# A change to a kernel

A Trainium2 kernel in raw Bass. Each change is traced through the code before it is run; then its result is given, and at the end why.

## The inputs

The reference program's inputs, by name, type and shape:

~~~text
r_dense_features: float32 [1024, 13]
r_sparse_features: int32 [1024, 7]
L0_rec_tokenizers: int32 [10000]
L0_rec_emb_tables: float32 [7, 10000, 64]
L0_rec_dw1: float32 [13, 64]
L0_rec_db1: float32 [64]
L0_rec_dw2: float32 [64, 32]
L0_rec_db2: float32 [32]
L0_rec_sw1: float32 [7, 64, 64]
L0_rec_sb1: float32 [7, 64]
L0_rec_sw2: float32 [7, 64, 32]
L0_rec_sb2: float32 [7, 32]
L0_rec_pw1: float32 [65536, 512]
L0_rec_pb1: float32 [512]
L0_rec_pw2: float32 [512, 1]
L0_rec_pb2: float32 [1]
~~~

## The kernel

This version passes the check below. Parts that the changes do not touch are left out, as marked.

~~~python
from contextlib import ExitStack
import concourse.bass as bass
from concourse import mybir
ALU = mybir.AluOpType
ACT = mybir.ActivationFunctionType
AX_X = mybir.AxisListType.X
F32 = mybir.dt.float32
F32R = mybir.dt.float32r
I32 = mybir.dt.int32
U32 = mybir.dt.uint32
P = 128
def rec_kernel(nc, dense, sparse, tokens, emb, dw1, db1, dw2, db2, sw1, sb1, sw2, sb2, pw1, pb1, pw2, pb2, out):
    B, D_DENSE = dense.shape
    F, CARD, E = emb.shape
    S_OUT = sw2.shape[2]
    C = (F + 1) * S_OUT
    N_HID = pw1.shape[1]
    BT = B // P
    HALF = 512
    NH = B // HALF
    NT = N_HID // P
    N_PAIRS = (F - 1) // 2
    D_PAD = 32
    K_DENSE = D_DENSE + 1
    assert E == sw1.shape[2] == dw1.shape[1] and 2 * E == P and C == 2 * P and dw2.shape[1] == S_OUT == 32
    assert NT * NH == 8 and BT * P == B and BT == 8 and D_DENSE < D_PAD
    INNER, BLOCK, GROUP, SQUARES, PAIRS = "inner", "block", "group", "squares", "pairs"
    ROUNDS = [(INNER, 0, 0, 1), (BLOCK, 32, 0, 4), (INNER, 0, 1, 1)]
    for z in range(1, C // 64):
        ROUNDS += [(BLOCK, 32, z, 4)] + [(INNER, 0, 2 * z + k, 1) for k in range(2 if z < 3 else 0)]
    for k in range(4):
        ROUNDS += [(GROUP, 64, k, 8)]
    for k in range(4):
        ROUNDS += [(GROUP, 128, k, 16)] + [(INNER, 0, 6 + k, 1)] * (k < 2)
    ROUNDS += [(GROUP, 8, 0, 4), (GROUP, 4, 0, 2), (GROUP, 2, 0, 1), (SQUARES, 0, 0, 1), (PAIRS, 1, 0, 1)]
    STEP_ROUND = [r for r, (_, _, _, n) in enumerate(ROUNDS) for _ in range(n)]
    FIRST = [STEP_ROUND.index(r) for r in range(len(ROUNDS))]
    STEPS = len(STEP_ROUND)
    LAST = STEPS - 1
    SQUARE_STEP = LAST - 1
    assert STEPS == 129 and ROUNDS[STEP_ROUND[SQUARE_STEP]][0] == SQUARES
    TOWER_STEPS = (3, 9, 14)
    SPARE = 6
    PARKED_STEPS = (30, 40)
    HEAD_STEP = 60
    FEATURES_NEEDED = {2: (1,), 3: (2,), 6: (3,), 9: (4,), 10: (0,)}
    W_RING = 4
    CHUNK = 1000
    N_CHUNKS = CARD // CHUNK
    TOK_P = 80
    Q = BT * F
    assert CARD % CHUNK == 0 and CARD % TOK_P == 0
    def buffer_of(r):
        return 0 if r == 0 else (r - 1) % 3
    def tile_at(h, j):
        return 4 * (j % 2) + 2 * h + j // 2
    with ExitStack() as ctx:
        def sb(name, shape, dt=F32):
            return ctx.enter_context(nc.sbuf_tensor(name, shape, dt))
        def sem(name):
            return ctx.enter_context(nc.semaphore(name))
        c_dram = nc.dram_tensor("features_dram", (C, B), F32, kind="Internal")
        psum = ctx.enter_context(nc.psum_tensor("psum", [P, 8, HALF], F32))
        query = sb("query", [P, BT, F], I32)
        query_hi = sb("query_hi", [P, BT, F], I32)
        query_lo = sb("query_lo", [P, BT, F], I32)
        query_hi_f = sb("query_hi_f", [P, Q])
        query_lo_f = sb("query_lo_f", [P, Q])
        valid = sb("valid", [P, BT, F])
        found = sb("found", [P, BT, F])
        table_start = sb("table_start", [P, BT, F], I32)
        row = sb("row", [P, BT, F], U32)
        tok = sb("tok", [TOK_P, CARD // TOK_P], I32)
        tok_want = sb("tok_want", [TOK_P, CARD // TOK_P], I32)
# ... lines 75 to 82 left out
        still = sb("still", [P, 2 * P], F32R)
        dense_raw = sb("dense_raw", [P, BT, D_DENSE])
        dense_in = sb("dense_in", [P, BT, D_PAD])
        dense_t = sb("dense_t", [P, 2, P])
        hidden_d = sb("hidden_d", [P, HALF])
        w1_d = sb("w1_d", [P, E])
        w2_d = sb("w2_d", [P, S_OUT])
        w2_lane_d = sb("w2_lane_d", [P, 4, P])
        bias_d = sb("bias_d", [P, 4])
        bias_lane_first = sb("bias_lane_first", [P, 1])
        first_in = sb("first_in", [P, BT, E])
        first_t = sb("first_t", [P, HALF])
        first_hid = hidden_d
        w1_first = sb("w1_first", [P, P])
        w2_first = sb("w2_first", [P, S_OUT])
        w2_lane_first = sb("w2_lane_first", [P, P])
        bias1_first = sb("bias1_first", [P, 1])
        tower_in = sb("tower_in", [P, BT, 2 * N_PAIRS, E])
        w1 = sb("w1", [P, N_PAIRS, E])
        w2 = sb("w2", [P, NH, N_PAIRS, S_OUT])
        bias1 = sb("bias1", [P, NH, N_PAIRS])
        bias2 = sb("bias2", [P, N_PAIRS])
        tower_in_t = sb("tower_in_t", [P, N_PAIRS, B])
        hidden = sb("hidden", [P, NT, B])
        feat = sb("feat", [2 * S_OUT, N_PAIRS, B])
        tok_hi = hidden[:, 0, 0:CHUNK].bitcast(I32)
        tok_lo = hidden[:, 1, 0:CHUNK].bitcast(I32)
# ... lines 110 to 112 left out
        rank_i = tower_in_t[:, 1, 0:CHUNK].bitcast(I32)
        rows = sb("rows", [P, 3, 2, B])
        prod = sb("prod", [P, 2, 2, B])
        x_head = sb("x_head", [P, 2, 2, B], F32R)
        x_tail = sb("x_tail", [P, 2, 2, B], F32R)
        w_ij = sb("w_ij", [P, W_RING, 2, N_HID])
        w_ji = sb("w_ji", [P, W_RING, 2, N_HID])
        w_head = sb("w_head", [P, 2, 2, N_HID], F32R)
        w_tail = sb("w_tail", [P, 2, 2, N_HID], F32R)
        head_b1 = hidden[:, 3, 0:N_HID]
        head_w2 = hidden[:, 3, N_HID:2 * N_HID]
        head_b2 = sb("head_b2", [P, 1])
        bias_row = sb("bias_row", [P, N_HID])
        parked = sb("parked", [P, N_PAIRS, NH, HALF])
        bias_src = parked[:, 0, 1, 0:S_OUT]
# ... lines 128 to 148 left out
        bias_row_loaded = sem("bias_row_loaded")
# ... lines 150 to 167 left out
        first_settled = sem("first_settled")
        first_gathered = sem("first_gathered")
        gathered = [sem(f"gathered_{p}") for p in range(N_PAIRS)]
        dense_transposed = sem("dense_transposed")
# ... lines 172 to 175 left out
        seed_done = sem("seed_done")
        lane_ready = sem("lane_ready")
        lower0_ready = sem("lower0_ready")
        lower1_ready = sem("lower1_ready")
# ... lines 180 to 197 left out
        feat_stored = [sem(f"feat_stored_{n}") for n in range(2 + N_PAIRS)]
        rows_loaded = [sem(f"rows_loaded_{b}") for b in range(3)]
        lower_spread = sem("lower_spread")
        early_w_loaded = [sem(f"early_w_loaded_{u}") for u in range(2)]
# ... lines 202 to 204 left out
        w_summed = sem("w_summed")
        prod_ready = sem("prod_ready")
        w_head_ready = sem("w_head_ready")
        x_head_ready = sem("x_head_ready")
        w_tail_ready = sem("w_tail_ready")
        x_tail_ready = sem("x_tail_ready")
        steps_done = sem("steps_done")
        bank_done = sem("bank_done")
        bank_closed = sem("bank_closed")
        bank_parked = sem("bank_parked")
        bank_summed = sem("bank_summed")
        bias_parked = sem("bias_parked")
        logits_done = sem("logits_done")
        result_ready = sem("result_ready")
        result_stored = sem("result_stored")
        def w_dmas(s):
            kind = ROUNDS[STEP_ROUND[s]][0]
            return {INNER: 4, SQUARES: 2, PAIRS: 2}.get(kind, 3)
        def w_count(s):
            return 16 * sum(w_dmas(n) for n in range(s % W_RING, s + 1, W_RING) if n > 0)
        def row_dmas(r):
            kind, m, _k, _n = ROUNDS[r]
            if r < 2:
                return 0
            if kind in (SQUARES, PAIRS):
                return 2
            return 2 if kind in (INNER, BLOCK) or m == 128 else 5
        def row_count(r):
            return 16 * sum(row_dmas(n) for n in range(r + 1) if buffer_of(n) == buffer_of(r))
        def has_sum(s):
            return ROUNDS[STEP_ROUND[s]][0] != SQUARES
        def sum_count(s):
            return sum(has_sum(n) for n in range(s + 1))
        def has_spread(s):
            return ROUNDS[STEP_ROUND[s]][0] in (INNER, BLOCK, GROUP)
        def spread_count(s):
            return sum(has_spread(n) for n in range(1, s + 1))
        def lower_at(s):
            r = STEP_ROUND[s]
            kind, m, k, n = ROUNDS[r]
            first = {BLOCK: 0, GROUP: k * 2 * n}.get(kind, 0)
            return first + 2 * (s - FIRST[r])
        def lanes(kind, m, upper, lower):
            if kind == BLOCK:
                return [[upper, 32], [8 * lower, 4]]
            by_group = [2 * m * (upper + lower), P // m]
            return [[upper, m], by_group] if m >= 64 else [by_group, [upper, m]]
        def w_rows(first, pattern, width=1):
            return bass.AP(pw1.tensor, first * N_HID, [[s * N_HID, n] for s, n in pattern] + [[1, width * N_HID]])
        def inner_rows(k, u, to):
            base = k * 32 * (C + 1)
            if to is w_ij:
                return w_rows(base + 8 * u * C + 16, [[1, 16], [C, 8]])
            return w_rows(base + 16 * C + 8 * u, [[C, 16], [1, 8]])
        def load_first_weights(eng, u, to):
            eng.dma_start(to[:, 0, u, :], inner_rows(0, u, to)).then_inc(early_w_loaded[u], 16)
        def load_weights(eng, s):
            kind, m, k, _n = ROUNDS[STEP_ROUND[s]]
            slot = s % W_RING
            loaded = w_loaded[slot]
            if kind == INNER:
                for u in range(2):
                    eng.dma_start(w_ij[:, slot, u, :], inner_rows(k, u, w_ij)).then_inc(loaded, 16)
                    eng.dma_start(w_ji[:, slot, u, :], inner_rows(k, u, w_ji)).then_inc(loaded, 16)
                return
            if kind == SQUARES:
                for u in range(2):
                    eng.dma_start(w_ij[:, slot, u, :], w_rows(u * P * (C + 1), [[C + 1, P]])).then_inc(loaded, 16)
                return
            t, tiles = lower_at(s), 1 if kind == PAIRS else 2
            origin = k * 64 * (C + 1) if kind == BLOCK else 0
            shape = GROUP if kind == PAIRS else kind
            for u in range(tiles):
                eng.dma_start(w_ij[:, slot, u, :], w_rows(origin + (t + u) * C + m, lanes(shape, m, 1, C))
                              ).then_inc(loaded, 16)
            eng.dma_start(w_ji[:, slot, 0:tiles, :].rearrange("p u n -> p (u n)"),
                          w_rows(origin + m * C + t, lanes(shape, m, C, 1), tiles)).then_inc(loaded, 16)
        def feat_rows(first, pattern):
            return bass.AP(c_dram, first * B, [[s * B, n] for s, n in pattern] + [[1, B]])
        def load_rows(eng, r):
            kind, m, k, _n = ROUNDS[r]
            b = buffer_of(r)
            if kind == INNER:
                eng.dma_start(rows[:, b, 0, :], feat_rows(32 * k + 16, [[1, 16], [0, 8]])).then_inc(rows_loaded[b], 16)
                eng.dma_start(rows[:, b, 1, :], feat_rows(32 * k, [[0, 4], [1, 32]])).then_inc(rows_loaded[b], 16)
            elif kind == SQUARES:
                for u in range(2):
                    eng.dma_start(rows[:, b, u, :], feat_rows(P * u, [[1, P]])).then_inc(rows_loaded[b], 16)
            elif kind == PAIRS:
                for u in range(2):
                    eng.dma_start(rows[:, b, u, :], feat_rows(1 - u, [[2, P]])).then_inc(rows_loaded[b], 16)
            else:
                first = k * 64 if kind == BLOCK else 0
                eng.dma_start(rows[:, b, 0, :], feat_rows(first + m, lanes(kind, m, 1, 0))).then_inc(rows_loaded[b], 16)
                if kind == BLOCK or m == 128:
                    eng.dma_start(rows[:, b, 1, :], feat_rows(first if kind == BLOCK else k * 32, [[0, 4], [1, 32]])
                                  ).then_inc(rows_loaded[b], 16)
                    return
                for q in range(4):
                    if m == 64:
                        lower = feat_rows(k * 16, [[1, 16], [128, 2]])
                    else:
                        lower = feat_rows(64 * q, [[2 * m, 32 // m], [1, m]])
                    eng.dma_start(rows[32 * q:32 * q + 32, b, 1, :], lower).then_inc(rows_loaded[b], 16)
        def spread_mask(s, u):
            kind, m, _k, _n = ROUNDS[STEP_ROUND[s]]
            t = 2 * (s - FIRST[STEP_ROUND[s]]) + u
            if kind == INNER:
                return [8 * u + lane % 8 for lane in range(32)]
            if kind == BLOCK:
                return [8 * (lane % 4) + t for lane in range(32)]
            if m == 128:
                return [t] * 32
            if m == 64:
                return [2 * t + lane % 2 for lane in range(32)]
            return [lane // m * m + t for lane in range(32)]
        END_ORDER = [6, 7, 4, 5, 0, 1, 2, 3]
        QUARTERS = [(0, 0), (0, 1), (1, 0), (1, 1)]
        def cols(h):
            return slice(h * HALF, (h + 1) * HALF)
        def tower_bank(h):
            return SPARE + h
        block = ctx.enter_context(nc.Block())
        @block.sync
        def _(sp):
            sp.dma_start(dense_raw[:], dense.rearrange("(p t) d -> p t d", t=BT)).then_inc(dense_loaded, 16)
            sp.dma_start(w1_d[0:D_DENSE, :], dw1).then_inc(w1_d_loaded, 16)
            sp.dma_start(w2_d[:], bass.AP(dw2.tensor, 0, [[0, NH], [S_OUT, E], [1, S_OUT]])).then_inc(w2_d_loaded, 16)
            load_first_weights(sp, 0, w_ij)
            sp.dma_start(tok[:], tokens.rearrange("(p n) -> p n", p=TOK_P)).then_inc(tok_loaded, 16)
            load_first_weights(sp, 1, w_ij)
            sp.dma_start(bias_row[0:P:32, :], bass.AP(pb1.tensor, 0, [[0, P // 32], [1, N_HID]])
                         ).then_inc(bias_row_loaded, 16)
            sp.wait_ge(first_zeroed, 1)
            for h in range(NH):
                at = slice(E * h, E * h + E)
                sp.dma_start(w1_first[at, at], sw1[0]).then_inc(first_loaded, 16)
                sp.dma_start(w2_first[at, :], sw2[0]).then_inc(first_loaded, 16)
            load_weights(sp, 1)
            with nc.allow_non_contiguous_dma(reason="a few hundred values"):
                for h in range(NH):
                    sp.dma_start(bias1_first[E * h:E * h + E, :], sb1[0:1].rearrange("f h -> h f")
                                 ).then_inc(first_loaded, 16)
                sp.dma_start(bias_lane_first[:], bass.AP(sb2.tensor, 0, [[1, S_OUT], [0, P // S_OUT], [1, 1]])
                             ).then_inc(first_loaded, 16)
            for s in range(2, W_RING):
                load_weights(sp, s)
            for side in range(2):
                at = slice(E * side, E * side + E)
                sp.dma_start(w1[at, :, :], sw1[1 + side:F:2].rearrange("f e h -> e f h")).then_inc(pairs_loaded, 16)
                for h in range(NH):
                    sp.dma_start(w2[at, h, :, :], sw2[1 + (side + h) % 2:F:2].rearrange("f h o -> h f o")
                                 ).then_inc(pairs_loaded, 16)
            with nc.allow_non_contiguous_dma(reason="a few hundred values"):
                for side in range(2):
                    at = slice(E * side, E * side + E)
                    for h in range(NH):
                        sp.dma_start(bias1[at, h, :], sb1[1 + (side + h) % 2:F:2].rearrange("f h -> h f")
                                     ).then_inc(pairs_loaded, 16)
                    sp.dma_start(bias2[at, :], bass.AP(sb2.tensor, S_OUT, [[1, 2 * S_OUT], [2 * S_OUT, N_PAIRS]])
                                 ).then_inc(pairs_loaded, 16)
            for s in range(W_RING, STEPS):
                sp.wait_ge(w_tail_ready, s + 1 - W_RING)
                load_weights(sp, s)
                if s == HEAD_STEP:
                    for to, values in ((head_b1, pb1), (head_w2, pw2)):
                        sp.dma_start(to, bass.AP(values.tensor, 0, [[0, P], [1, N_HID]])).then_inc(head_loaded, 16)
                    sp.dma_start(head_b2[:], bass.AP(pb2.tensor, 0, [[0, P], [1, 1]])).then_inc(head_loaded, 16)
                late = FIRST[3] + 1
                r = {late - 1: None, late: 3}.get(s, STEP_ROUND[s] if s == FIRST[STEP_ROUND[s]] else None)
                if r is None:
                    continue
                for n in FEATURES_NEEDED.get(r, ()):
                    sp.wait_ge(feat_stored[n], 16)
                if r >= 4:
                    sp.wait_ge(prod_ready, FIRST[r - 2])
                load_rows(sp, r)
                if r in (3, 6, 9):
                    sp.wait_ge(rows_loaded[buffer_of(r)], row_count(r))
            sp.wait_ge(result_ready, 1)
            sp.dma_start(out.rearrange("(p t) -> p t", t=BT), result[:]).then_inc(result_stored, 16)
            sp.wait_ge(result_stored, 16)
        @block.gpsimd
        def _(pool):
            nc.gpsimd.memset(ident[:], 0.0).then_inc(ident_ready, 1)
            pool.wait_ge(ident_ready, 1)
            nc.gpsimd.affine_select(out=ident[:], in_=ident[:], compare_op=ALU.not_equal, fill=1.0, base=0,
                                    pattern=[[-1, P]], channel_multiplier=1).then_inc(ident_ready, 1)
            nc.gpsimd.iota(table_start[:], [[0, BT], [CARD, F]], base=0, channel_multiplier=0
                           ).then_inc(pool_consts, 1)
            nc.gpsimd.iota(tok_want[:], [[1, CARD // TOK_P]], base=0, channel_multiplier=CARD // TOK_P
                           ).then_inc(pool_consts, 1)
            pool.wait_ge(pool_consts, 2)
            pool.wait_ge(w1_d_loaded, 16)
            pool.wait_ge(bias1_d_loaded, 16)
            for q in range(1, 4):
                if q > 1:
                    pool.wait_ge(w1_d_copied, q - 1)
                nc.gpsimd.tensor_copy(w1_d[32 * q:32 * q + D_DENSE, :], w1_d[0:D_DENSE, :]).then_inc(w1_d_copied, 1)
            emb_rows = emb.rearrange("f c e -> (f c) e")
            def gather_first(done):
                for j in range(BT // NH):
                    for h in range(NH):
                        t = tile_at(h, j)
                        pool.indirect_dma_start(
                            out=first_in[:, 2 * j + h, :], out_offset=None, in_=emb_rows,
                            in_offset=bass.IndirectOffsetOnAxis(ap=row[:, t, 0:1], axis=0),
                        ).then_inc(done, 16)
            pool.wait_ge(rows_ready, 1)
            gather_first(first_gathered)
            pool.wait_ge(bad_ready, 1)
            bad = pool.value_load(bad_count[0:1, 0:1], min_val=0, max_val=CARD)
            with pool.If(bad > 0):
                nc.gpsimd.iota(rank_i, [[-1, CHUNK]], base=CARD, channel_multiplier=0).then_inc(rank_ready, 1)
                pool.wait_ge(rank_ready, 1)
                with pool.Fori(0, N_CHUNKS) as ch:
                    chunk = bass.AP(tokens.tensor, ch * CHUNK, [[0, P], [1, CHUNK]])
                    pool.dma_start(tok_all, chunk).then_inc(chunk_loaded, 16)
                    pool.wait_ge(chunk_used, ch + 1)
                pool.wait_ge(rows_fixed, 1)
                gather_first(first_again)
                pool.wait_ge(first_again, BT * 16)
            pool.sem_inc(first_settled, 1)
            for f in range(1, F):
                for t in range(BT):
                    pool.indirect_dma_start(
                        out=tower_in[:, t, f - 1, :], out_offset=None, in_=emb_rows,
                        in_offset=bass.IndirectOffsetOnAxis(ap=row[:, t, f:f + 1], axis=0),
                    ).then_inc(gathered[(f - 1) // 2], 16)
        @block.scalar
        def _(act):
            act.dma_start(query[:], sparse.rearrange("(p t) f -> p t f", t=BT)).then_inc(query_loaded, 16)
            act.dma_start(w1_d[D_DENSE:P:D_PAD, :], bass.AP(db1.tensor, 0, [[0, P // D_PAD], [1, E]])
                          ).then_inc(bias1_d_loaded, 16)
            act.wait_ge(ones_ready, 1)
            nc.scalar.activation(sigmoid_warm[:], ones[0:1, :], ACT.Sigmoid)
            act.dma_start(bias_src[0:P:32, :], bass.AP(db2.tensor, 0, [[0, P // 32], [1, S_OUT]])
                          ).then_inc(bias_src_loaded, 16)
            for u in range(2):
# ... lines 444 to 446 left out
            def split_weights(s):
                if s >= 2:
                    act.wait_ge(steps_done, s - 1)
                if has_sum(s):
                    act.wait_ge(w_summed, sum_count(s))
                else:
                    act.wait_ge(w_loaded[s % W_RING], w_count(s))
                tiles = 1 if s == LAST else 2
                nc.scalar.copy(w_head[:, s % 2, 0:tiles, :], w_ij[:, s % W_RING, 0:tiles, :]).then_inc(w_head_ready, 1)
            def split_products(s):
                act.wait_ge(prod_ready, s + 1)
                tiles = 1 if s == LAST else 2
                nc.scalar.copy(x_head[:, s % 2, 0:tiles, :], prod[:, s % 2, 0:tiles, :]).then_inc(x_head_ready, 1)
            def lower_lanes(u, h, bank):
                act.wait_ge(seed_done, 2 * NH * u + h + 1)
                nc.scalar.activation(prod[:, 0, u, cols(h)], psum[:, bank, :], ACT.Identity, bias=bias_d[:, u:u + 1]
                                     ).then_inc(lower1_ready if u else lower0_ready, 1)
            def lower_rows(h):
                act.wait_ge(seed_done, 3 * NH + h + 1)
                nc.scalar.activation(rows[:, 0, 1, cols(h)], psum[:, 4 + h, :], ACT.Identity, bias=bias_d[:, 3:4]
                                     ).then_inc(lane_ready, 1)
            def early_heads(n):
                u, h = QUARTERS[n]
                if n < 3:
                    act.wait_ge(early_prod, n + 1)
                else:
                    act.wait_ge(prod_ready, 1)
                ins = nc.scalar.copy(x_head[:, 0, u, cols(h)], prod[:, 0, u, cols(h)])
                if n < 3:
                    ins.then_inc(early_head, 1)
                else:
                    ins.then_inc(x_head_ready, 1)
# ... lines 479 to 491 left out
            lower_rows(1)
            act.wait_ge(lane_ready, NH)
            act.dma_start(feat_rows(0, [[1, S_OUT]]), rows[0:S_OUT, 0, 1, :]).then_inc(feat_stored[0], 16)
            act.wait_ge(first_loaded, 7 * 16)
            nc.scalar.copy(w2_lane_first[:].rearrange("p (r q) -> p r q", r=S_OUT),
                           w2_first[:].unsqueeze(2).to_broadcast([P, S_OUT, P // S_OUT])).then_inc(w2_first_ready, 1)
            act.wait_ge(first_done, 1)
            nc.scalar.copy(first_t[:], psum[:, 6, :]).then_inc(first_t_ready, 1)
# ... lines 500 to 502 left out
            for h in range(NH):
                act.wait_ge(first_done, 3 + h)
                nc.scalar.activation(rows[:, 0, 0, cols(h)], psum[:, 6 + h, :], ACT.Identity,
                                     bias=bias_lane_first[:]).then_inc(first_lane_ready, 1)
            split_weights(1)
            act.wait_ge(first_prod, 1)
            nc.scalar.copy(x_head[:, 1, :, cols(0)], prod[:, 1, :, cols(0)]).then_inc(first_head, 1)
            act.wait_ge(prod_ready, 2)
            nc.scalar.copy(x_head[:, 1, :, cols(1)], prod[:, 1, :, cols(1)]).then_inc(x_head_ready, 1)
            act.wait_ge(first_lane_ready, NH)
            act.dma_start(feat_rows(S_OUT, [[1, S_OUT]]), rows[0:P:4, 0, 0, :]).then_inc(feat_stored[1], 16)
            def tower_inputs(p):
                for h in range(NH):
                    act.wait_ge(transposed, NH * p + h + 1)
                    nc.scalar.copy(tower_in_t[:, p, cols(h)], psum[:, tower_bank(h), :]).then_inc(in_t_ready, 1)
            def tower_hidden(p):
                act.wait_ge(pairs_loaded, 12 * 16)
                for h in range(NH):
                    act.wait_ge(layer1_done, 4 * p + 2 * h + 2)
                    nc.scalar.activation(hidden[:, p, cols(h)], psum[:, tower_bank(h), :], ACT.Relu,
                                         bias=bias1[:, h, p:p + 1]).then_inc(hidden_ready, 1)
            def tower_features(p):
                for h in range(NH):
                    act.wait_ge(layer2_done, 4 * p + 2 * h + 2)
                    at = slice(2 * S_OUT * h, 2 * S_OUT * h + 2 * S_OUT)
                    nc.scalar.activation(feat[:, p, cols(h)], psum[at, tower_bank(h), :], ACT.Identity,
                                         bias=bias2[at, p:p + 1]).then_inc(feat_ready, 1)
                act.wait_ge(feat_ready, NH * (p + 1))
                act.dma_start(feat_rows(64 * (p + 1), [[1, 64]]), feat[:, p, :]).then_inc(feat_stored[2 + p], 16)
            for s in range(2, STEPS):
                p = TOWER_STEPS.index(s - 1) if s - 1 in TOWER_STEPS else None
                if p is not None:
                    for n in range(NH):
                        act.wait_ge(bank_closed, NH * p + n + 1)
                        nc.scalar.copy(parked[:, p, n, :], psum[:, SPARE + n, :]).then_inc(bank_parked, 1)
                split_weights(s)
                if p is not None:
                    tower_inputs(p)
                split_products(s)
                if p is not None:
                    tower_hidden(p)
                    tower_features(p)
            act.wait_ge(head_loaded, 48)
            act.wait_ge(logits_done, BT)
            nc.scalar.activation(result[:], logits[:], ACT.Sigmoid, bias=head_b2[:]).then_inc(result_ready, 1)
        @block.vector
        def _(dve):
            chain = [0]
            def link(ins):
                chain[0] += 1
                ins.then_inc(dve_step, 1)
                dve.wait_ge(dve_step, chain[0])
            v = nc.vector
            def upper_product(n):
                u, h = QUARTERS[n]
                dve.wait_ge(seed_done, NH + h + 1)
                if u:
                    dve.wait_ge(lower1_ready, h + 1)
                else:
                    dve.wait_ge(lower0_dve if h else lower0_ready, 1)
                v.scalar_tensor_tensor(out=prod[:, 0, u, cols(h)], in0=psum[:, 6 + h, :], scalar=bias_d[:, 2:3],
                                       in1=prod[:, 0, u, cols(h)], op0=ALU.add, op1=ALU.mult
                                       ).then_inc(early_prod if n < 3 else prod_ready, 1)
            def early_sum(u):
                dve.wait_ge(early_w_loaded[u], 2 * 16)
                v.tensor_tensor(w_ij[:, 0, u, :], w_ij[:, 0, u, :], w_ji[:, 0, u, :], ALU.add
                                ).then_inc(w_summed if u else early_w_sum, 1)
# ... lines 570 to 577 left out
            dve.wait_ge(query_loaded, 16)
            link(v.tensor_scalar(valid[:], query[:], 0.0, None, ALU.is_ge))
            link(v.scalar_tensor_tensor(out=valid[:], in0=query[:], scalar=float(CARD - 1), in1=valid[:],
                                        op0=ALU.is_le, op1=ALU.mult))
# ... lines 582 to 593 left out
            v.tensor_copy(bias_line[64:65].rearrange("p (a r) -> p a r", r=8),
                          bias_src[64:65, 16:32].unsqueeze(2).to_broadcast([1, 16, 8])).then_inc(bias_src_ready, 1)
            v.tensor_copy(bias_line[96:97].rearrange("p (a r) -> p a r", r=S_OUT),
                          bias_src[96:97].unsqueeze(1).to_broadcast([1, P // S_OUT, S_OUT])).then_inc(bias_src_ready, 1)
            dve.wait_ge(w2_d_loaded, 16)
            v.tensor_copy(w2_lane_d[:, 0, :].rearrange("p (q r) -> p q r", r=8),
# ... lines 600 to 602 left out
            dve.wait_ge(dense_layer1, 4)
            v.tensor_scalar(hidden_d[:, 2 * P:HALF], psum[:, 3, 0:2 * P], 0.0, None, ALU.max
                            ).then_inc(hidden_d_ready, 1)
            dve.wait_ge(bias_d_done, 1)
            v.tensor_copy(bias_d[:], psum[:, 4, 0:4]).then_inc(bias_d_ready, 1)
            v.tensor_copy(w2_lane_d[:, 1, :].rearrange("p (q r) -> p q r", r=8),
                          w2_d[:, 8:16].unsqueeze(1).to_broadcast([P, P // 8, 8])).then_inc(w2_lane_ready, 1)
            v.tensor_copy(w2_lane_d[:, 3, :].rearrange("p (q r) -> p q r", r=S_OUT),
                          w2_d[:].unsqueeze(1).to_broadcast([P, P // S_OUT, S_OUT])).then_inc(w2_lane_ready, 1)
            def sum_weights(s):
                tiles = 1 if s == LAST else 2
                slot = s % W_RING
                flat = "p u n -> p (u n)"
                dve.wait_ge(w_loaded[slot], w_count(s))
                v.tensor_tensor(w_ij[:, slot, 0:tiles].rearrange(flat), w_ij[:, slot, 0:tiles].rearrange(flat),
                                w_ji[:, slot, 0:tiles].rearrange(flat), ALU.add).then_inc(w_summed, 1)
            def weight_tails(s):
                tiles = 1 if s == LAST else 2
                dve.wait_ge(w_head_ready, s + 1)
                v.tensor_tensor(w_tail[:, s % 2, 0:tiles, :], w_ij[:, s % W_RING, 0:tiles, :],
                                w_head[:, s % 2, 0:tiles, :].bitcast(F32), ALU.subtract).then_inc(w_tail_ready, 1)
            def product_tails(s):
                tiles = 1 if s == LAST else 2
                dve.wait_ge(x_head_ready, s + 1)
                v.tensor_tensor(x_tail[:, s % 2, 0:tiles, :], prod[:, s % 2, 0:tiles, :],
                                x_head[:, s % 2, 0:tiles, :].bitcast(F32), ALU.subtract).then_inc(x_tail_ready, 1)
            def spread_lower(s):
                r = STEP_ROUND[s]
                b = buffer_of(r)
                if s >= 2:
                    dve.wait_ge(x_tail_ready, s - 1)
                if r >= 2:
                    dve.wait_ge(rows_loaded[b], row_count(r))
                if not has_spread(s):
                    return
                for u in range(2):
                    ins = v.stream_shuffle(prod[:, s % 2, u, :], rows[:, b, 1, :], spread_mask(s, u))
                ins.then_inc(lower_spread, 1)
            def multiply(s):
                kind = ROUNDS[STEP_ROUND[s]][0]
                b = buffer_of(STEP_ROUND[s])
                if kind == SQUARES:
                    ins = v.tensor_tensor(prod[:, s % 2], rows[:, b], rows[:, b], ALU.mult)
                elif kind == PAIRS:
                    ins = v.tensor_tensor(prod[:, s % 2, 0, :], rows[:, b, 0, :], rows[:, b, 1, :], ALU.mult)
                else:
                    dve.wait_ge(lower_spread, spread_count(s))
                    ins = v.tensor_tensor(prod[:, s % 2], prod[:, s % 2],
                                          rows[:, b, 0:1, :].to_broadcast([P, 2, B]), ALU.mult)
                ins.then_inc(prod_ready, 1)
            def early_tails(n):
                u, h = QUARTERS[n]
                if n < 3:
                    dve.wait_ge(early_head, n + 1)
                else:
                    dve.wait_ge(x_head_ready, 1)
                ins = v.tensor_tensor(x_tail[:, 0, u, cols(h)], prod[:, 0, u, cols(h)],
                                      x_head[:, 0, u, cols(h)].bitcast(F32), ALU.subtract)
                if n < 3:
                    ins.then_inc(early_tail, 1)
                else:
                    ins.then_inc(x_tail_ready, 1)
            def add_parked(p):
                for n in range(NH):
                    dve.wait_ge(bank_parked, NH * p + n + 1)
                    link(v.tensor_tensor(parked[:, 0, n, :], parked[:, 0, n, :], parked[:, p, n, :], ALU.add))
# ... lines 669 to 693 left out
            sum_weights(1)
            dve.wait_ge(lane_ready, NH)
            spread_lower(1)
            dve.wait_ge(bad_ready, 1)
            bad = dve.value_load(bad_count[0:1, 0:1], min_val=0, max_val=CARD)
            with dve.If(bad > 0):
                gen = [0]
                def glink(ins):
                    gen[0] += 1
                    ins.then_inc(gen_step, 1)
                    dve.wait_ge(gen_step, gen[0])
# ... lines 705 to 712 left out
                with dve.Fori(0, N_CHUNKS) as ch:
# ... lines 714 to 730 left out
                    dve.wait_ge(gen_step, ch * per_chunk + (before + per_chunk - 1))
                    v.tensor_scalar(rank, rank, -float(CHUNK), None, ALU.add).then_inc(gen_step, 1)
                    dve.wait_ge(gen_step, ch * per_chunk + (before + per_chunk))
                    dve.sem_inc(chunk_used, 1)
                end = before + per_chunk * N_CHUNKS
                best3 = best[:].rearrange("p (t f) -> p t f", f=F)
                v.tensor_scalar(valid[:], best3, 0.0, None, ALU.is_gt).then_inc(gen_step, 1)
                v.tensor_scalar(found[:], best3, -1.0, float(CARD), ALU.mult, ALU.add).then_inc(gen_step, 1)
                dve.wait_ge(gen_step, end + 2)
                v.tensor_tensor(found[:], found[:], valid[:], ALU.mult).then_inc(gen_step, 1)
                dve.wait_ge(gen_step, end + 3)
                dve.wait_ge(first_gathered, BT * 16)
                v.tensor_tensor(row[:], found[:], table_start[:], ALU.add).then_inc(rows_fixed, 1)
            dve.wait_ge(lower_spread, 1)
# ... lines 745 to 782 left out
        def _(pe):
            def keep_warm(n, bank):
                for _n in range(n):
                    pe.matmul(psum[:, bank, 0:2 * P], warm[:, 0:P], warm[:], start=True, stop=True)
# ... lines 787 to 809 left out
            def seeds(side, bank_0, bank_1):
                for h, bank in enumerate((bank_0, bank_1)):
                    at = slice(E * h, E * h + E)
                    pe.matmul(psum[:, bank, :], w2_lane_d[at, side, :], hidden_d[at, :], start=True, stop=True
                              ).then_inc(seed_done, 1)
# ... lines 815 to 820 left out
            TERMS = ((w_head, x_head), (w_tail, x_head), (w_head, x_tail))
            def product(bank, term, parity, u, start=False, stop=False):
                w, x = TERMS[term]
                return pe.matmul(psum[:, bank, :], x[:, parity, u, bank * P:(bank + 1) * P], w[:, parity, u, :],
                                 start=start, stop=stop)
            def step_products(step, parity, closing=False):
                pe.wait_ge(w_head_ready, step + 1)
                if isinstance(step, int) and step == 1:
                    pe.wait_ge(first_head, 1)
                    for u in range(2):
                        for bank in range(NT):
                            product(bank, 0, parity, u)
                pe.wait_ge(x_head_ready, step + 1)
                for u in range(2):
                    for bank in range(NT if isinstance(step, int) and step == 1 else 0, 8):
                        product(bank, 0, parity, u)
                pe.wait_ge(w_tail_ready, step + 1)
                for u in range(2):
                    for bank in range(8):
                        product(bank, 1, parity, u)
                pe.wait_ge(x_tail_ready, step + 1)
                if closing:
                    for bank in (6, 7):
                        product(bank, 2, parity, 0)
                        product(bank, 2, parity, 1, stop=True).then_inc(bank_closed, 1)
                for u in range(2):
                    for bank in range(6 if closing else 8):
                        ins = product(bank, 2, parity, u)
                ins.then_inc(steps_done, 1)
            FIRST_HALF, SECOND_HALF = (0, 1, 2, 3), (4, 5)
            def add_zeros(n):
                for _n in range(n):
                    pe.matmul(psum[:, 0, 0:2 * P], still[:, 0:P], still[:], start=False, stop=False)
            pe.wait_ge(bias_row_loaded, 16)
            pe.wait_ge(lower0_ready, 1)
            pe.wait_ge(lower0_dve, 1)
            for bank in FIRST_HALF:
                at = slice(32 * bank, 32 * bank + 1)
                pe.matmul(psum[:, bank, :], warm[at, 0:P].bitcast(F32), bias_row[at, :], start=True, stop=False)
            pe.wait_ge(still_ready, 1)
            add_zeros(4)
            pe.wait_ge(early_w_head, 1)
            pe.wait_ge(early_head, 1)
            for bank in FIRST_HALF:
                product(bank, 0, 0, 0)
            add_zeros(1)
            pe.wait_ge(early_w_tail, 1)
            for bank in FIRST_HALF:
                product(bank, 1, 0, 0)
            pe.wait_ge(lower1_ready, NH)
            pe.wait_ge(w2_lane_ready, 4)
            seeds(3, 4, 5)
            pe.wait_ge(prod_ready, 1)
            pe.wait_ge(tok_checked, 1)
            pe.matmul(psum[0:1, 7, 0:1], tok_bad_any[:], ones[0:TOK_P, :], start=True, stop=True
                      ).then_inc(bad_summed, 1)
            pe.wait_ge(w_head_ready, 1)
            pe.wait_ge(early_head, 3)
            for bank in FIRST_HALF:
                product(bank, 0, 0, 1)
            pe.wait_ge(w_tail_ready, 1)
            for bank in FIRST_HALF:
                product(bank, 1, 0, 1)
            pe.wait_ge(early_tail, 1)
            for bank in FIRST_HALF:
                product(bank, 2, 0, 0)
            pe.wait_ge(prod_ready, 1)
            pe.wait_ge(first_gathered, BT * 16)
            pe.wait_ge(first_settled, 1)
            for j in range(4):
                ins = pe.transpose(psum[:, 6, j * P:(j + 1) * P],
                                   first_in[:, 2 * j:2 * j + 2, :].rearrange("p t e -> p (t e)"), ident[:])
            ins.then_inc(first_done, 1)
            pe.wait_ge(lane_ready, NH)
            for bank in SECOND_HALF:
                for term in range(2):
                    product(bank, term, 0, 0, start=term == 0)
            pe.wait_ge(x_head_ready, 1)
            pe.wait_ge(first_loaded, 7 * 16)
            pe.wait_ge(first_t_ready, 1)
            pe.wait_ge(bad_ready, 1)
            pe.matmul(psum[:, 7, :], w1_first[:], first_t[:], start=True, stop=True).then_inc(first_done, 1)
            for term in range(2):
                for bank in SECOND_HALF:
                    product(bank, term, 0, 1)
            pe.wait_ge(early_tail, 2)
            for bank in SECOND_HALF:
                product(bank, 2, 0, 0)
            pe.wait_ge(w2_first_ready, 1)
            pe.wait_ge(first_hid_ready, 1)
            for h in range(NH):
                at = slice(E * h, E * h + E)
                pe.matmul(psum[:, 6 + h, :], w2_lane_first[at, :], first_hid[at, :], start=True, stop=True
                          ).then_inc(first_done, 1)
            pe.wait_ge(early_tail, 3)
            for bank in FIRST_HALF:
                product(bank, 2, 0, 1)
            pe.wait_ge(x_tail_ready, 1)
            for bank in SECOND_HALF:
                product(bank, 2, 0, 1)
            for bank in (6, 7):
                pe.wait_ge(first_lane_ready, bank - 5)
                for u in range(2):
                    for term in range(3):
                        ins = product(bank, term, 0, u, start=u == 0 and term == 0)
            ins.then_inc(steps_done, 1)
            def transposes(p):
                pe.wait_ge(gathered[p], 2 * BT * 16)
                for h in range(NH):
                    pe.wait_ge(bank_parked, NH * p + h + 1)
                    for j in range(BT // NH):
                        slots = tower_in[:, tile_at(h, j), 2 * p:2 * p + 2, :].rearrange("p s e -> p (s e)")
                        ins = pe.transpose(psum[:, tower_bank(h), j * P:(j + 1) * P], slots, ident[:])
                    ins.then_inc(transposed, 1)
            def layer1(p):
                for h in range(NH):
                    pe.wait_ge(in_t_ready, NH * p + h + 1)
                    for side in range(2):
                        at, to = E * side, E * ((side + h) % 2)
                        pe.matmul(psum[to:to + E, tower_bank(h), :], w1[at:at + E, p, :],
                                  tower_in_t[at:at + E, p, cols(h)], start=True, stop=True).then_inc(layer1_done, 1)
            def layer2(p):
                for h in range(NH):
                    pe.wait_ge(hidden_ready, NH * p + h + 1)
                    for side in range(2):
                        at, to = E * ((side + h) % 2), 2 * S_OUT * h + S_OUT * side
                        pe.matmul(psum[to:to + S_OUT, tower_bank(h), :], w2[at:at + E, h, p, :],
                                  hidden[at:at + E, p, cols(h)], start=True, stop=True).then_inc(layer2_done, 1)
            def tower_step(p, step, parity):
                low = [(term, u, bank) for term in range(3) for u in range(2) for bank in range(SPARE)]
                def others(first, last):
                    for n in range(first, last):
                        if n == 0:
                            pe.wait_ge(w_head_ready, step + 1)
                            pe.wait_ge(x_head_ready, step + 1)
                        elif n == 12:
                            pe.wait_ge(w_tail_ready, step + 1)
                        elif n == 24:
                            pe.wait_ge(x_tail_ready, step + 1)
                        term, u, bank = low[n]
                        product(bank, term, parity, u)
                a, b, c = (24, 29, 33) if p == 0 else (12, 20, 28)
                others(0, a)
                transposes(p)
                others(a, b)
                layer1(p)
                others(b, c)
                layer2(p)
                others(c, 36)
                for h in range(NH):
                    pe.wait_ge(feat_ready, NH * p + h + 1)
                    for term in range(3):
                        for u in range(2):
                            ins = product(SPARE + h, term, parity, u, start=term == 0 and u == 0)
                ins.then_inc(steps_done, 1)
            for step in range(1, 16):
                if step in TOWER_STEPS:
                    pe.wait_ge(pairs_loaded, 12 * 16)
                    tower_step(TOWER_STEPS.index(step), step, step % 2)
                else:
                    step_products(step, step % 2, closing=step + 1 in TOWER_STEPS)
            with pe.Fori(8, SQUARE_STEP // 2) as it:
                for parity in range(2):
                    step_products(it * 2 + parity, parity)
            for step in range(SQUARE_STEP // 2 * 2, SQUARE_STEP):
                step_products(step, step % 2)
            pe.wait_ge(w_tail_ready, SQUARE_STEP + 1)
            pe.wait_ge(x_tail_ready, SQUARE_STEP + 1)
            for bank in END_ORDER:
                for term in range(3):
                    product(bank, term, SQUARE_STEP % 2, 0)
            pe.wait_ge(w_tail_ready, LAST + 1)
            pe.wait_ge(x_tail_ready, LAST + 1)
            LEFT = [(parity, u, term) for parity, u in ((SQUARE_STEP % 2, 1), (LAST % 2, 0)) for term in range(3)]
            for bank in END_ORDER:
                for parity, u, term in LEFT:
                    ins = product(bank, term, parity, u, stop=(parity, u, term) == LEFT[-1])
                ins.then_inc(bank_done, 1)
_INS = ["r_dense_features", "r_sparse_features", "L0_rec_tokenizers", "L0_rec_emb_tables", "L0_rec_dw1",
        "L0_rec_db1", "L0_rec_dw2", "L0_rec_db2", "L0_rec_sw1", "L0_rec_sb1", "L0_rec_sw2", "L0_rec_sb2",
        "L0_rec_pw1", "L0_rec_pb1", "L0_rec_pw2", "L0_rec_pb2"]
def kernel(**inputs):
# ... lines 1003 to 1007 left out
    for name in _INS:
        a = np.ascontiguousarray(inputs[name])
        arrays[f"in_{name}"] = a
        args.append(nc.dram_tensor(f"in_{name}", a.shape, mybir.dt.from_np(a.dtype), kind="ExternalInput").ap())
    out = nc.dram_tensor("out_probability", (arrays["in_r_dense_features"].shape[0],), F32, kind="ExternalOutput").ap()
# ... lines 1013 to 1016 left out
~~~

## The check

Each version is built for the chip and then run in the instruction-level simulator with its race detector on. The run must end, and the outputs must be finite and agree with the reference within bounds. A version can fail by a data race, a semaphore race, a deadlock, NaN or inf, wrong values, a read of memory that it has not written, or a refusal by the build. The simulator fills memory that was never written with NaN and refuses most reads of bytes that still belong to an earlier tile. The race detector takes semaphore waits and drains, with what follows from them, as order. Queue order serves between TensorE's matmuls and transposes, except in the row-tile case below; on another engine it does not order a compute instruction's write after an earlier compute instruction's read, whatever the distance. It also counts as data races, when nothing orders them, two engines on one PSUM bank and 32-partition quadrant, reads included; two matmuls from different row tiles of one tiling mode into one bank and quadrant; and two Pool instructions in which different Q7 cores both read or both write the same 16 partitions, the cores being counted from each operand's start partition. A wait on an engine's compute instruction covers its earlier compute instructions. Most reads of SBUF or PSUM bytes last written under another tensor's name are refused, padding included.

## Change 1, to the kernel above

~~~diff
--- before.py
+++ after.py
@@ -39,11 +39,12 @@
     LAST = STEPS - 1
     SQUARE_STEP = LAST - 1
     assert STEPS == 129 and ROUNDS[STEP_ROUND[SQUARE_STEP]][0] == SQUARES
-    TOWER_STEPS = (3, 9, 14)
+    TOWER_STEPS = (4, 9, 14)
     SPARE = 6
     PARKED_STEPS = (30, 40)
     HEAD_STEP = 60
-    FEATURES_NEEDED = {2: (1,), 3: (2,), 6: (3,), 9: (4,), 10: (0,)}
+    FEATURES_NEEDED = {2: (1,), 6: (3,), 9: (4,), 10: (0, 2)}
+    DIRECT_ROUND = 3
     W_RING = 4
     CHUNK = 1000
     N_CHUNKS = CARD // CHUNK
@@ -226,6 +227,8 @@
             kind, m, _k, _n = ROUNDS[r]
             if r < 2:
                 return 0
+            if r == DIRECT_ROUND:
+                return 2 * P // S_OUT
             if kind in (SQUARES, PAIRS):
                 return 2
             return 2 if kind in (INNER, BLOCK) or m == 128 else 5
@@ -331,10 +334,10 @@
             sp.dma_start(w1_d[0:D_DENSE, :], dw1).then_inc(w1_d_loaded, 16)
             sp.dma_start(w2_d[:], bass.AP(dw2.tensor, 0, [[0, NH], [S_OUT, E], [1, S_OUT]])).then_inc(w2_d_loaded, 16)
             load_first_weights(sp, 0, w_ij)
+            sp.dma_start(bias_row[0:P:32, :], bass.AP(pb1.tensor, 0, [[0, P // 32], [1, N_HID]])
+                         ).then_inc(bias_row_loaded, 16)
             sp.dma_start(tok[:], tokens.rearrange("(p n) -> p n", p=TOK_P)).then_inc(tok_loaded, 16)
             load_first_weights(sp, 1, w_ij)
-            sp.dma_start(bias_row[0:P:32, :], bass.AP(pb1.tensor, 0, [[0, P // 32], [1, N_HID]])
-                         ).then_inc(bias_row_loaded, 16)
             sp.wait_ge(first_zeroed, 1)
             for h in range(NH):
                 at = slice(E * h, E * h + E)
@@ -347,6 +350,7 @@
                                  ).then_inc(first_loaded, 16)
                 sp.dma_start(bias_lane_first[:], bass.AP(sb2.tensor, 0, [[1, S_OUT], [0, P // S_OUT], [1, 1]])
                              ).then_inc(first_loaded, 16)
+            sp.wait_ge(first_gathered, BT * 16)
             for s in range(2, W_RING):
                 load_weights(sp, s)
             for side in range(2):
@@ -365,21 +369,22 @@
                                  ).then_inc(pairs_loaded, 16)
             for s in range(W_RING, STEPS):
                 sp.wait_ge(w_tail_ready, s + 1 - W_RING)
+                if s == FIRST[DIRECT_ROUND] + 2:
+                    sp.wait_ge(rows_loaded[buffer_of(DIRECT_ROUND)], row_count(DIRECT_ROUND))
                 load_weights(sp, s)
                 if s == HEAD_STEP:
                     for to, values in ((head_b1, pb1), (head_w2, pw2)):
                         sp.dma_start(to, bass.AP(values.tensor, 0, [[0, P], [1, N_HID]])).then_inc(head_loaded, 16)
                     sp.dma_start(head_b2[:], bass.AP(pb2.tensor, 0, [[0, P], [1, 1]])).then_inc(head_loaded, 16)
-                late = FIRST[3] + 1
-                r = {late - 1: None, late: 3}.get(s, STEP_ROUND[s] if s == FIRST[STEP_ROUND[s]] else None)
-                if r is None:
+                r = STEP_ROUND[s]
+                if s != FIRST[r] or r == DIRECT_ROUND:
                     continue
                 for n in FEATURES_NEEDED.get(r, ()):
                     sp.wait_ge(feat_stored[n], 16)
                 if r >= 4:
                     sp.wait_ge(prod_ready, FIRST[r - 2])
                 load_rows(sp, r)
-                if r in (3, 6, 9):
+                if r in (6, 9):
                     sp.wait_ge(rows_loaded[buffer_of(r)], row_count(r))
             sp.wait_ge(result_ready, 1)
             sp.dma_start(out.rearrange("(p t) -> p t", t=BT), result[:]).then_inc(result_stored, 16)
@@ -528,6 +533,13 @@
                     nc.scalar.activation(feat[:, p, cols(h)], psum[at, tower_bank(h), :], ACT.Identity,
                                          bias=bias2[at, p:p + 1]).then_inc(feat_ready, 1)
                 act.wait_ge(feat_ready, NH * (p + 1))
+                if p == 0:
+                    b = buffer_of(DIRECT_ROUND)
+                    for q in range(P // S_OUT):
+                        act.dma_start(rows[S_OUT * q:S_OUT * q + S_OUT, b, 1, :], feat[0:S_OUT, p, :]
+                                      ).then_inc(rows_loaded[b], 16)
+                        act.dma_start(rows[q:P:P // S_OUT, b, 0, :], feat[S_OUT:2 * S_OUT, p, :]
+                                      ).then_inc(rows_loaded[b], 16)
                 act.dma_start(feat_rows(64 * (p + 1), [[1, 64]]), feat[:, p, :]).then_inc(feat_stored[2 + p], 16)
             for s in range(2, STEPS):
                 p = TOWER_STEPS.index(s - 1) if s - 1 in TOWER_STEPS else None
@@ -959,7 +971,7 @@
                             pe.wait_ge(x_tail_ready, step + 1)
                         term, u, bank = low[n]
                         product(bank, term, parity, u)
-                a, b, c = (24, 29, 33) if p == 0 else (12, 20, 28)
+                a, b, c = 12, 20, 28
                 others(0, a)
                 transposes(p)
                 others(a, b)
~~~

### Trace

1. The diff in order:
   - `TOWER_STEPS` goes from (3, 9, 14) to (4, 9, 14).
   - `FEATURES_NEEDED` loses `3: (2,)`, its round 10 becomes `(0, 2)`, and `DIRECT_ROUND = 3` is new.
   - `row_dmas(3)` becomes `2 * P // S_OUT` = 8.
   - The `bias_row` DMA moves ahead of `tok`.
   - SP gains `sp.wait_ge(first_gathered, BT * 16)` before `load_weights(2)`.
   - SP gains a wait on `rows_loaded[buffer_of(3)]` at s = `FIRST[3] + 2`. The late handling of round 3 goes, and with it the wait after its load.
   - ACT gains eight SBUF-to-SBUF DMAs from `feat` to `rows` when p = 0.
   - The PE split for p = 0 becomes 12, 20, 28.

2. Round numbering. r0 INNER is step 0. r1 BLOCK 0 is steps 1–4. r2 INNER 1 is step 5. r3 BLOCK 1 is steps 6–9. r4 INNER k=2 is step 10 and r5 INNER k=3 is step 11. r6 BLOCK 2 is steps 12–15, r7 and r8 are steps 16 and 17, r9 is steps 18–21, and r10 starts at 22. The buffers are r2→1, r3→2, r4→0, r5→1, r6→2.

3. Tower at step 4. `closing=step + 1 in TOWER_STEPS` now falls on step 3, an ordinary `step_products`, so `bank_closed` reaches 2 there. ACT parks at s = 5. `split_weights(5)` waits `steps_done` ≥ 4, which is step 3's increment, given before tower step 4 begins. Steps 9 and 14 stand in the same relation to their neighbours. The counts agree.

4. Does the split 12, 20, 28 lack a wait? `others(12, 20)` meets n = 12 and waits `w_tail_ready` ≥ 5. `others(20, 28)` meets n = 24 and waits `x_tail_ready` ≥ 5. Each of the three waits is still reached before its term is used. `layer2` now stands behind `x_tail_ready` ≥ 5, which comes from `product_tails(4)`. DVE's `spread_lower(6)` itself waits `x_tail_ready` ≥ 5, so that tail is ahead of it.

5. Can step 6 deadlock on the direct rows? `spread_lower(6)` waits `rows_loaded[2]` ≥ 128. ACT supplies it in iteration s = 5, after `split_products(5)`, which needs `prod_ready` ≥ 6, that is `multiply(5)`. The DVE loop that would show whether `multiply(5)` precedes `spread_lower(6)` is left out, so no claim is made about it. The printed lines show no cycle.

6. New SP wait on `first_gathered` ≥ 128. The gather needs `rows_ready`, derived from `query`, and Pool's `w1_d_loaded` and `bias1_d_loaded`, all issued earlier. It adds 8 × 16 = 128, and the bad-token path uses `first_again` instead. The loads behind the wait (w slots 2 and 3, pairs) feed later steps. No printed line makes the gather depend on them.

7. `bias_row`. Only the queue position changes. PE still waits `bias_row_loaded` ≥ 16, and `tok` keeps `tok_loaded`. Closed by those waits.

8. Direct copy contents. `load_rows(3)` would have put feature 64+i at partition 32q+i in tile 1, and feature 96+a at partitions 4a..4a+3 in tile 0. The new DMAs put `feat[0:32]` at `rows[32q:32q+32, 2, 1]` and `feat[32:64]` at `rows[q:128:4, 2, 0]`. Row i of `feat` at p = 0 is feature 64+i by `feat_rows(64 * (p + 1), [[1, 64]])`. The same layout results. Partitions are stepped in dim 0 only, and the shapes are [32, 1024] on both sides.

9. Is `feat` ready, and is buffer 2 free? `act.wait_ge(feat_ready, NH * (p + 1))` precedes the DMAs. Round 3 is the first round in buffer 2. The next writer, r6, sits behind `prod_ready` ≥ `FIRST[4]` = 10, so `multiply` of steps 6–9 has finished reading.

10. Semaphore counts on `rows_loaded[2]`. Eight DMAs of 16 give 128 = `row_count(3)`, and r6 adds 32 for 160. The waits for 128 take the full sum, and r6's increments come behind SP's own wait at s = 8 and behind `prod_ready` ≥ 10, after DVE passed 128. No foreign increment can meet that wait.

11. Who still reads features 64–127 from `features_dram`? The removed entry `3: (2,)` made SP wait `feat_stored[2]` ≥ 16 before round 3. Since SP runs in order, it covered all later loads as well. Round 3 no longer reads DRAM, but round 4 is INNER with k = 2: `feat_rows(32 * k + 16, [[1, 16], [0, 8]])` reads rows 80–95 and `feat_rows(32 * k, [[0, 4], [1, 32]])` reads rows 64–95. Round 5, k = 3, reads rows 96–127. All were stored by `feat_rows(64 * (p + 1), [[1, 64]])` at p = 0.

12. Does anything else order that store before SP's load at s = 10? SP's waits up to there are `w_tail_ready` ≥ 7, `rows_loaded[2]` ≥ 128, `feat_stored[1]`, and `prod_ready` ≥ `FIRST[2]` = 5. `FEATURES_NEEDED.get(4, ())` is empty, and `feat_stored[2]` is first waited on at round 10, step 22.

13. Could `rows_loaded[2]` ≥ 128 imply the store? The store is issued on ACT after the eight row DMAs, so their completion says nothing about a later DMA. `w_tail_ready` ≥ 7 follows from ACT's `split_weights(6)`, issued after the store. That orders the start of the store but not its data. The Trainium skill's DMA page says two DMAs are not ordered by engine or queue, and a dependent DMA must wait on the first one's completion semaphore. The only increment for the store's data is `feat_stored[2]`. No printed line between the store and rounds 4 and 5 waits for it.

14. Would the simulator instead read NaN? The store is issued around step 5 and the load around step 10, so in simulated time the bytes have probably landed. The fault is then the missing order itself, which the race detector judges without needing bad timing.

15. Weighing. Layout, counts, buffer reuse and tower timing close. The DVE ordering in step 5 remains unseen. The certain fault is the DRAM write of rows 64–127 on ACT's queue against SP's reads in rounds 4 and 5, with no wait on `feat_stored[2]` until round 10. The forecast is a data race on `features_dram`, first met at the round 4 load.

Verdict before the run: it fails with a data race (chance of passing: 6 in 100).

### Result

The version failed with a data race.

~~~text
RaceCondition: Single-core race (core 0)
READ(features_dram) without proper synchronization with prior op WRITE(features_dram) that updates feat_stored_2 to 16, but this READ only waited on feat_stored_2 >= 0. Both are SDMA packets (numbered per (queue, engine) ring, over the whole run, in the order their producers registered them): prior is packets on HWDGE queue of Activation (qActDynamicHW) engines 0,1,2,3,4,5,6,7,8,9,10,11,12,13,14,15 (#15 on engine 0); current is packets on HWDGE queue of SP (qSPDynamicHW) engines 0,1,2,3,4,5,6,7,8,9,10,11,12,13,14,15 (#60 on engine 0): different DMA queues, and nothing but a waited semaphore or [cut]
Prior Instruction I-1039 : ACT DMACopy out=[dt.float32@features_dram_set+65536:[[1024, 64], [1, 1024]]] in=[dt.float32@feat_set:[[3072, 64], [1, 1024]]] queue=qActDynamicHW mode=Copy oob_is_err=True cce_op=AluOpType.bypass single_packet=False ant_dge_precooked=False  update:S[feat_stored_2]+=16
Current Instruction I-124 :  SP DMACopy wait:S[prod_ready]>=5 out=[dt.float32@rows_set:[[6144, 128], [1, 1], [1, 1024]]] in=[dt.float32@features_dram_set+81920:[[1024, 16], [0, 8], [1, 1024]]] queue=qSPDynamicHW mode=Copy oob_is_err=True cce_op=AluOpType.bypass single_packet=False ant_dge_precooked=False  update:S[rows_loaded_0]+=16
~~~

## Trying a fix

Steps 11 to 13 hold. I-1039 stores 64 rows at offset 65536, row 64. I-124 reads from 81920, row 80, with only `prod_ready` ≥ 5, `FIRST[2]`: round 4's load. Round 4 must wait for `feat_stored[2]`; SP's program order then covers rounds 5 and 10.

~~~diff
--- before.py
+++ after.py
@@ -44,5 +44,5 @@
     PARKED_STEPS = (30, 40)
     HEAD_STEP = 60
-    FEATURES_NEEDED = {2: (1,), 6: (3,), 9: (4,), 10: (0, 2)}
+    FEATURES_NEEDED = {2: (1,), 4: (2,), 6: (3,), 9: (4,), 10: (0,)}
     DIRECT_ROUND = 3
     W_RING = 4
~~~

SP now waits for the full 16 of `feat_stored[2]` before round 4, the first DRAM reader of rows 64 to 127. ACT issues that store at s = 5 and needs nothing from SP's round 4 load, so no cycle appears. Semaphore counts and memory stay unchanged, and the direct copy is kept. A second fault in the new tower timing or in left-out DVE lines remains the main risk, judged small. Chance of passing: 89 in 100.

The patched version passed the check.

The run confirms the added wait: the race on `features_dram` is gone and no second fault showed. The patched version was not run on a chip. The patch cures the fault and keeps the direct copy. It gives up only the freedom of round 4's loads, and of what SP issues after them, to start before the store of rows 64–127 has landed.

## Why change 1 failed

The rule is in the Trainium skill's DMA page: a DMA that reads what an earlier one wrote needs a wait on that one's completion semaphore, since neither queue nor engine orders them. Before the change, SP's wait at round 3 protected the loads of rounds 4 and 5 as well, because SP runs in order. A chip run could read stale rows; how often was not run.

The trace in hindsight. The forecast was right, and steps 11 to 13 decided it. Step 14 has a false part: it puts the load "around step 10", but SP's iteration s = 10 runs ahead of the compute and waits only for step 6's weight tails and for `prod_ready` ≥ 5, so the load can follow the store much sooner. Step 12's list also leaves out `first_zeroed` and `first_gathered`, which say nothing of the store. Step 5 rests on the left-out DVE loop; the patched version keeps the direct copy and passes. Step 14's "have probably landed" is a guess about simulated time, and the results leave it open.

To carry over. When a change removes a DMA's reader together with its semaphore wait, list the later instructions, on that engine or ordered after it, that touch the stored bytes, and check that each still follows a wait on the store's own completion semaphore.
